# Two-layer relational graph convolution with residual and layer norm in raw Bass: setup of the feature-major aggregation buffer and the phases that use it

A Trainium2 kernel in raw Bass, reviewed for correctness before it was run.

## The reference

~~~python
import numpy as np
import jax
import jax.numpy as jnp
def _softmax(x, axis=-1):
    return jax.nn.softmax(x, axis=axis)
def _gelu(x):
    return jax.nn.gelu(x, approximate=True)
def _silu(x):
    return jax.nn.silu(x)
def _sigmoid(x):
    return jax.nn.sigmoid(x)
def _layernorm(x, axis=-1, eps=1e-05):
    m = jnp.mean(x, axis=axis, keepdims=True)
    v = jnp.var(x, axis=axis, keepdims=True)
    return (x - m) / jnp.sqrt(v + eps)
def _scatter_add(tgt, idx, src, axis=0):
    return tgt.at[idx].add(src)
def _segment_sum(src, seg, n):
    return jax.ops.segment_sum(src, seg, n)
kernel_name = 'mk_gnn_resnorm_d1_gnn_r8_859a8e'
def setup_inputs(seed: int=0):
    np.random.seed(seed)
    _w = jnp.asarray
    def _rec_inputs():
        import jax
        import jax.numpy as jnp
        _gk = jax.random.key(seed)
        x = -0.0003713 + 1 * jax.random.normal(jax.random.fold_in(_gk, 1), (12500, 128), jnp.float32)
        src = jax.random.randint(jax.random.fold_in(_gk, 2), (200000,), 0, 12500, jnp.int32)
        dst = jax.random.randint(jax.random.fold_in(_gk, 3), (200000,), 0, 12500, jnp.int32)
        _o = jnp.argsort(dst, stable=True)
        src = src[_o]
        dst = dst[_o]
        edge_type_8 = jax.random.randint(jax.random.fold_in(_gk, 12), (200000,), 0, 8, jnp.int32)
        return (x, src, dst, edge_type_8)
    x, src, dst, edge_type_8 = _rec_inputs()
    def _L0_gnn_setup():
        import jax, jax.numpy as jnp
        import numpy as np
        N_NODES = 12500
        N_EDGES = 200000
        HIDDEN = 128
        N_REL = 8
        N_BASES = 8
        N_LAYERS = 2
        def _rgcn_conv(x, src, dst, et, basis, comp, root, bias):
            W = jnp.einsum('rb,bio->rio', comp, basis)
            xw = jnp.einsum('ni,rio->nro', x, W)
            msgs = xw[src, et]
            seg = dst * N_REL + et
            summed = jax.ops.segment_sum(msgs, seg, num_segments=N_NODES * N_REL)
            cnt = jax.ops.segment_sum(jnp.ones((msgs.shape[0],), x.dtype), seg, num_segments=N_NODES * N_REL)
            mean = summed / jnp.maximum(cnt, 1.0)[:, None]
            agg = mean.reshape(N_NODES, N_REL, HIDDEN).sum(axis=1)
            return agg + x @ root + bias
        key = jax.random.key(seed)
        ks = jax.random.split(key, 8)
        x = jax.random.normal(ks[0], (N_NODES, HIDDEN), dtype=jnp.float32)
        edge_index = jax.random.randint(ks[1], (2, N_EDGES), 0, N_NODES, dtype=jnp.int64)
        edge_type = jax.random.randint(ks[2], (N_EDGES,), 0, N_REL, dtype=jnp.int64)
        s = 1.0 / np.sqrt(HIDDEN)
        basis = jax.random.normal(ks[3], (N_LAYERS, N_BASES, HIDDEN, HIDDEN), dtype=jnp.float32) * s
        comp = jax.random.normal(ks[4], (N_LAYERS, N_REL, N_BASES), dtype=jnp.float32) * (1.0 / np.sqrt(N_BASES))
        root = jax.random.normal(ks[5], (N_LAYERS, HIDDEN, HIDDEN), dtype=jnp.float32) * s
        bias = jnp.zeros((N_LAYERS, HIDDEN), dtype=jnp.float32)
        return {'x': x, 'edge_index': edge_index, 'edge_type': edge_type, 'basis': basis, 'comp': comp, 'root': root, 'bias': bias}
    _L0_gnn_all = _L0_gnn_setup()
    _L0_gnn_in = {k: v for k, v in _L0_gnn_all.items() if k in ('basis', 'comp', 'root', 'bias')}
    del _L0_gnn_all
    return {'x': x, 'src': src, 'dst': dst, 'edge_type_8': edge_type_8, 'L0_gnn_basis': _L0_gnn_in['basis'], 'L0_gnn_comp': _L0_gnn_in['comp'], 'L0_gnn_root': _L0_gnn_in['root'], 'L0_gnn_bias': _L0_gnn_in['bias']}
def reference(x, src, dst, edge_type_8, L0_gnn_basis, L0_gnn_comp, L0_gnn_root, L0_gnn_bias):
    import jax
    import jax.numpy as jnp
    def _L0_gnn_ref(x, edge_index, edge_type, basis, comp, root, bias):
        import jax, jax.numpy as jnp
        import numpy as np
        N_NODES = 12500
        N_EDGES = 200000
        HIDDEN = 128
        N_REL = 8
        N_BASES = 8
        N_LAYERS = 2
        def _rgcn_conv(x, src, dst, et, basis, comp, root, bias):
            W = jnp.einsum('rb,bio->rio', comp, basis)
            xw = jnp.einsum('ni,rio->nro', x, W)
            msgs = xw[src, et]
            seg = dst * N_REL + et
            summed = jax.ops.segment_sum(msgs, seg, num_segments=N_NODES * N_REL)
            cnt = jax.ops.segment_sum(jnp.ones((msgs.shape[0],), x.dtype), seg, num_segments=N_NODES * N_REL)
            mean = summed / jnp.maximum(cnt, 1.0)[:, None]
            agg = mean.reshape(N_NODES, N_REL, HIDDEN).sum(axis=1)
            return agg + x @ root + bias
        src, dst = (edge_index[0], edge_index[1])
        h = x
        for l in range(N_LAYERS):
            h_new = _rgcn_conv(h, src, dst, edge_type, basis[l], comp[l], root[l], bias[l])
            h_new = jax.nn.relu(h_new)
            h = h_new + h
        return h
    edge_index = jnp.stack([src, dst])
    x = _layernorm(x + _L0_gnn_ref(x, edge_index, edge_type_8, L0_gnn_basis, L0_gnn_comp, L0_gnn_root, L0_gnn_bias), axis=-1)
    return x
_drawn_inputs = setup_inputs
def setup_inputs(seed=0):
    import zlib
    import numpy as np
    out = dict(_drawn_inputs(seed))
    spreads = {'L0_gnn_bias': (0.0, 0.1)}
    factors = {}
    for name, (base, spread) in spreads.items():
        noise = np.random.default_rng([zlib.crc32(name.encode()), seed]).standard_normal(out[name].shape)
        drawn = base * np.exp(spread * noise) if base else spread * noise
        out[name] = jnp.asarray(drawn.astype(out[name].dtype))
    for name, factor in factors.items():
        out[name] = (out[name] * factor).astype(out[name].dtype)
    return out
~~~

## The kernel before

This version read memory that it had not written, or went out of bounds:

~~~text
RuntimeError: Attempt to read data for sbuf tensor aggT (id: 7) accessed memory that's partially uninitialized
~~~

~~~python
import numpy as np
import concourse.bass as bass
from concourse import mybir
from concourse.alu_op_type import AluOpType as ALU
from contextlib import ExitStack
F32 = mybir.dt.float32
I32 = mybir.dt.int32
ACT = mybir.ActivationFunctionType
P = 128
EPS = 1e-5
def build(nc, x, srcT, src_tail, dst, et, basis, comp, root, bias, out):
    N, H = x.shape
    E = dst.shape[0]
    LAYERS, RELS, BASES = comp.shape
    TILES = -(-E // P)
    FULL = E // P
    WIN = P // RELS
    WINDOWS = -(-N // WIN)
    BATCH = 8
    BATCHES = -(-(TILES + WINDOWS - 1) // BATCH)
    GROUPS = -(-BATCHES * BATCH // P)
    RING = 96
    HALF = RING // 2
    FLIGHT = 16
    LAG = RING - FLIGHT
    ROUNDS = TILES // RING
    REST = TILES - ROUNDS * RING
    assert REST <= HALF and ROUNDS >= 4
    ROWS = 125
    COLS = E // ROWS
    BLK = COLS // 64
    assert ROWS * COLS == E and COLS % 64 == 0 and E % 64 == 0
    TROWS = -(-TILES // P)
    TLAST = TILES - (TROWS - 1) * P
    CH = 512
    CHUNKS = -(-N // CH)
    SPAN = 8
    assert SPAN * P >= P + WINDOWS
    BIG = 100000.0
    def width(c):
        return min(CH, N - c * CH)
    def parts(c):
        return [(k, min(P, width(c) - k)) for k in range(0, width(c), P)]
    pairs = nc.dram_tensor("pairs", (TILES, 2 * P), F32).ap()
    h1_rows = nc.dram_tensor("h1_rows", (N, H), F32).ap()
    step_tile = nc.dram_tensor("step_tile", (GROUPS * P, 2), I32).ap()
    step_col = nc.dram_tensor("step_col", (GROUPS * P, 1), I32).ap()
    OFF0 = 15
    tile_step = nc.dram_tensor("tile_step", (16 + TROWS * P, 1), I32).ap()
    with ExitStack() as ctx:
        def sb(name, shape, dt=F32):
            return ctx.enter_context(nc.sbuf_tensor(name, shape, dt))
        def sem(name):
            return ctx.enter_context(nc.semaphore(name))
        hT = sb("hT", [P, N])
        aggT = sb("aggT", [P, (WINDOWS + 1) * WIN])
        ring = sb("ring", [P, RING * P])
        relnorm = sb("relnorm", [P, 2, GROUPS * P])
        W = sb("W", [P, LAYERS, RELS * H])
        onehot = sb("onehot", [P, 2 * BATCH, P])
        S = sb("S", [P, 2, BATCH * P])
        rows = sb("rows", [P, 2 * BATCH, P])
        iota = rows[:, 0:SPAN, :].rearrange("p k c -> p (k c)")
        seg_order = sb("seg_order", [P, P])
        ident = sb("ident", [P, P])
        ones = sb("ones", [P, P])
        part = sb("part", [P, 1])
        step_no = sb("step_no", [P, GROUPS])
        tile_base = sb("tile_base", [P, TROWS])
        rootW = sb("rootW", [P, LAYERS, H])
        biasT = sb("biasT", [P, LAYERS])
        compB = sb("compB", [P, LAYERS * RELS * BASES])
        idx = sb("idx", [P, 2, HALF], I32)
        idx_rest = sb("idx_rest", [P, REST], I32)
        sched_i = sb("sched_i", [TROWS, P], I32)
        before = sb("before", [TROWS, TROWS])
        carry = sb("carry", [TROWS, 1])
        offT = sb("offT", [P, TROWS])
        one_dd = sb("one_dd", [P, TROWS, 2])
        found = sb("found", [P, GROUPS, 2])
        tmpg = sb("tmpg", [P, 3, GROUPS])
        win128 = sb("win128", [P, GROUPS])
        idxg = sb("idxg", [P, GROUPS], I32)
        stile = sb("stile", [P, GROUPS, 2], I32)
        scol = sb("scol", [P, GROUPS], I32)
        pair_in = sb("pair_in", [P, 2, 2, 2, 64])
        rel_in = sb("rel_in", [P, 2, 2, P])
        pad_pair = sb("pad_pair", [1, 2, 64])
        first_last = sb("first_last", [P, 4])
        ends = sb("ends", [P, 2 * RELS])
        bounds = sb("bounds", [P, 4 * RELS])
        init = sb("init", [P, 2 * RELS])
        stats = sb("stats", [P, 2, 4, 6])
        moments = sb("moments", [P, 2, 4, 2])
        rstd = sb("rstd", [P, 2, 3, 4])
        epsc = sb("epsc", [P, 1])
        bank = [ctx.enter_context(nc.psum_tensor(f"bank{i}", [P, 512], F32)) for i in range(8)]
        a = 0
        def carve(n):
            nonlocal a
            v = aggT[0:ROWS, a:a + n]
            a += n
            return v
        dst_f = carve(COLS + 2)
        et_f = carve(COLS)
        keep = carve(COLS + 1)
        pair_f = carve(2 * COLS)
        count = carve(COLS)
        mine = carve(COLS)
        dst_i, et_i = dst_f.bitcast(I32), et_f.bitcast(I32)
        total = dst_f[:, 0:COLS]
        pair_v = pair_f.rearrange("p (b t k) -> p b t k", t=2, k=64)
        key = pair_v[:, :, 0, :]
        tile_nodes = aggT[0:TROWS, a:a + 2 * P].bitcast(I32).rearrange("p (k j) -> p k j", k=2)
        tile_win = aggT[0:TROWS, a + 2 * P:a + 4 * P].rearrange("p (k j) -> p k j", k=2)
        sched = aggT[0:TROWS, a + 4 * P:a + 8 * P].rearrange("p (k j) -> p k j", k=4)
        assert a + 8 * P <= aggT.shape[1]
        spare = relnorm[:, :, :].rearrange("p t s -> p (t s)")
        MASKS = 12
        mask = hT[:, 0:MASKS * SPAN * P].rearrange("p (b s) -> p b s", b=MASKS)
        diag = spare[:, 0:8 * P].rearrange("p (k c) -> p k c", c=P)
        at = 8 * P
        boundT = spare[0:RELS, at:at + 4 * P].rearrange("p (k c) -> p k c", k=4)
        runT = spare[0:RELS, at + 4 * P:at + 8 * P].rearrange("p (k c) -> p k c", k=4)
        assert at + 8 * P <= 2 * GROUPS * P
        basis_sb = onehot[:, :, :].rearrange("p (l b) o -> p l b o", l=LAYERS)
        x_in = S[:, :, :].rearrange("p a (b c) -> p (a b) c", b=2)
        rows_out = x_in
        final_x = onehot[:, :, :].rearrange("p (a b) o -> p a (b o)", a=4)
        iota_done, const_done = sem("iota_done"), sem("const_done")
        cleared = sem("cleared")
        tiles_in, edges_in, weights_in, rest_in = sem("tiles_in"), sem("edges_in"), sem("weights_in"), sem("rest_in")
        x_loaded = [sem(f"x_loaded{k}") for k in range(4)]
        x_turned, x_kept = sem("x_turned"), sem("x_kept")
        diag_made, diag_used, w_summed, w_kept = sem("diag_made"), sem("diag_used"), sem("w_summed"), sem("w_kept")
        dve_step = sem("dve_step")
        to_pe, from_pe = sem("sched_to_pe"), sem("sched_from_pe")
        mask_made, mask_used = sem("mask_made"), sem("mask_used")
        sched_ready, tables_out = sem("sched_ready"), sem("tables_out")
        bounds_to_pe, bounds_from_pe = sem("bounds_to_pe"), sem("bounds_from_pe")
        pairs_ready, pairs_out = sem("pairs_ready"), sem("pairs_out")
        pair_got = [sem(f"pair_got{k}") for k in range(2)]
        rel_made, table_turned, table_kept = sem("rel_made"), sem("table_turned"), sem("table_kept")
        h1_made, h1_turned, h1_kept = sem("h1_made"), sem("h1_turned"), sem("h1_kept")
        h1_out = [sem(f"h1_out{k}") for k in range(4)]
        h2_made, h2_turned, v_made, ln_ready, ln_done = (sem("h2_made"), sem("h2_turned"), sem("v_made"),
                                                         sem("ln_ready"), sem("ln_done"))
        var_ready, std_ready = sem("var_ready"), sem("std_ready")
        x_again = [sem(f"x_again{k}") for k in range(4)]
        out_done = [sem(f"out_done{k}") for k in range(4)]
        class Layer:
            def __init__(self, n):
                self.n = n
                self.got = [sem(f"got{k}_{n}") for k in range(FLIGHT)]
                self.idx_in = [sem(f"idx_in{k}_{n}") for k in range(2)]
                self.landed = sem(f"landed_{n}")
                self.root_made = sem(f"root_made_{n}")
                self.agg_ready = sem(f"agg_ready_{n}")
                self.onehots = sem(f"onehots_{n}")
                self.weighted = sem(f"weighted_{n}")
                self.scattered = sem(f"scattered_{n}")
                self.s_kept = sem(f"s_kept_{n}")
                self.projected = sem(f"projected_{n}")
                self.added = sem(f"added_{n}")
        layers = [Layer(n) for n in range(LAYERS)]
        def move_rows(eng, dram, sbuf, c, to_dram, done):
            whole = width(c) // P * P
            for lo, n, w in ((0, P, whole), (whole, width(c) - whole, width(c) - whole)):
                if w:
                    d = dram[c * CH + lo:c * CH + lo + w, :].rearrange("(t p) f -> p t f", p=n)
                    s = sbuf[0:n, lo:lo + w // n * H].rearrange("p (t f) -> p t f", f=H)
                    eng.dma_start(*((d, s) if to_dram else (s, d))).then_inc(done, 16)
        def store_rows(eng, dram, sbuf, c, done):
            move_rows(eng, dram, sbuf, c, True, done)
        def moves(c):
            return (width(c) >= P) + (width(c) % P > 0)
        def stores(k, upto=CHUNKS):
            return sum(moves(c) for c in range(k, upto, 4))
        def keep_w(act, q):
            act.wait_ge(w_summed, q + 1)
            nc.scalar.activation(W[:, q // 2, q % 2 * 512:(q % 2 + 1) * 512], bank[4 + q % 2][:], ACT.Copy).then_inc(w_kept, 1)
        def over_batches(eng, body):
            for b in range(4):
                body(b, b, b >= 2)
            turns = BATCHES // 4
            with eng.Fori(1, turns) as i:
                for u in range(4):
                    body(i * 4 + u, u, True)
            for b in range(turns * 4, BATCHES):
                body(b, b % 4, True)
        def norm(dve, v, c, link):
            q, x_v = c % 2, final_x[:, c % 4]
            dve.wait_ge(h2_turned, c + 1)
            dve.wait_ge(x_again[c % 4], 16 * stores(c % 4, c + 1))
            if c >= 2:
                dve.wait_ge(ln_done, c - 1)
            for k, n in parts(c):
                last = v.tensor_tensor(x_v[0:n, k:k + H], x_v[0:n, k:k + H], bank[q][0:n, k:k + H], ALU.add)
            last.then_inc(v_made, 1)
            dve.wait_ge(v_made, c + 1)
            for i, (k, n) in enumerate(parts(c)):
                if n < P:
                    link(v.memset(moments[:, q, i, :], 1.0))
                link(v.bn_stats(stats[0:n, q, i, :], x_v[0:n, k:k + H]))
            for i, (k, n) in enumerate(parts(c)):
                ins = v.bn_aggr(moments[0:n, q, i, :], stats[0:n, q, i, :])
            m = len(parts(c))
            link(ins)
            dve.sem_inc(var_ready, 1)
            dve.wait_ge(std_ready, c + 1)
            link(v.reciprocal(rstd[:, q, 1, 0:m], rstd[:, q, 0, 0:m]))
            link(v.scalar_tensor_tensor(rstd[:, q, 2, 0:m], moments[:, q, 0:m, 0], -1.0, rstd[:, q, 1, 0:m],
                                        ALU.mult, ALU.mult))
            dve.sem_inc(ln_ready, 1)
        block = ctx.enter_context(nc.Block())
        @block.gpsimd
        def _(pool):
            g = nc.gpsimd
            g.memset(idx_rest[:], 0)
            g.memset(ones[:], 1.0)
            g.iota(part[:], pattern=[[0, 1]], base=0, channel_multiplier=1, allow_small_or_imprecise_dtypes=True)
            g.iota(iota, pattern=[[1, SPAN * P]], base=0, channel_multiplier=0, allow_small_or_imprecise_dtypes=True)
            g.iota(seg_order[:].rearrange("p (r n) -> p r n", r=RELS), pattern=[[1, RELS], [RELS, WIN]], base=0,
                   channel_multiplier=0, allow_small_or_imprecise_dtypes=True)
            g.iota(step_no[:], pattern=[[P, GROUPS]], base=0, channel_multiplier=1, allow_small_or_imprecise_dtypes=True)
            g.iota(tile_base[:], pattern=[[P, TROWS]], base=0, channel_multiplier=0, allow_small_or_imprecise_dtypes=True)
            g.drain().then_inc(iota_done, 1)
            def gather(L, table, slot, index):
                g.indirect_dma_start(out=ring[:, slot * P:(slot + 1) * P], out_offset=None, in_=table,
                                     in_offset=bass.IndirectOffsetOnAxis(ap=index, axis=0)
                                     ).then_inc(L.got[slot % FLIGHT], 16)
            def turn(L, table, t):
                for slot in range(RING):
                    if slot % HALF == 0:
                        pool.wait_ge(L.idx_in[slot // HALF], 16 * (t + 1))
                        pool.nop(nofuse=True)
                    if isinstance(t, int) and t == 0:
                        if slot >= FLIGHT:
                            pool.wait_ge(L.landed, slot - FLIGHT + 1)
                    else:
                        pool.wait_ge(L.landed, t * RING + (slot - FLIGHT + 1))
                        pool.nop(nofuse=True)
                    gather(L, table, slot, idx[:, slot // HALF, slot % HALF:slot % HALF + 1])
            for L, table in zip(layers, (x, h1_rows)):
                if L.n == 1:
                    for k in range(4):
                        pool.wait_ge(h1_out[k], 16 * stores(k))
                turn(L, table, 0)
                if L.n == 0:
                    pool.wait_ge(sched_ready, 1)
                    pool.wait_ge(pairs_out, 32)
                    for k in range(GROUPS):
                        if k >= 2:
                            pool.wait_ge(rel_made, k - 1)
                        g.indirect_dma_start(out=pair_in[:, k % 2].rearrange("p b t k -> p (b t k)"), out_offset=None,
                                             in_=pairs, in_offset=bass.IndirectOffsetOnAxis(ap=idxg[:, k:k + 1], axis=0)
                                             ).then_inc(pair_got[k % 2], 16)
                with pool.Fori(1, ROUNDS) as t:
                    turn(L, table, t)
                pool.wait_ge(rest_in, 32)
                for slot in range(REST):
                    pool.wait_ge(L.landed, ROUNDS * RING + slot - FLIGHT + 1)
                    gather(L, table, slot, idx_rest[:, slot:slot + 1])
        @block.sync
        def _(sp):
            def load_idx(L, chunk, k):
                sp.dma_start(idx[:, k], srcT[:, bass.ds(chunk * HALF, HALF)]).then_inc(L.idx_in[k], 16)
            load_idx(layers[0], 0, 0)
            load_idx(layers[0], 1, 1)
            sp.wait_ge(cleared, 1)
            with nc.allow_non_contiguous_dma(reason="one element of each tile of edges"):
                def nodes_at(first, rows, cols, to):
                    span = dst[first:first + rows * cols * P].rearrange("(t j k) -> t j k", j=cols, k=P)
                    sp.dma_start(to, span[:, :, 0]).then_inc(tiles_in, 16)
                t = TROWS - 1
                nodes_at(0, t, P, tile_nodes[0:t, 0, :])
                nodes_at(t * P * P, 1, TLAST - 1, tile_nodes[t:t + 1, 0, 0:TLAST - 1])
                sp.dma_start(tile_nodes[t:t + 1, 0, TLAST - 1:TLAST],
                             dst[(TILES - 1) * P:(TILES - 1) * P + 1].rearrange("(a b) -> a b", a=1)).then_inc(tiles_in, 16)
                nodes_at(P - 1, 1, P - 1, tile_nodes[0:1, 1, 1:P])
                nodes_at(P * P - 1, t - 1, P, tile_nodes[1:t, 1, :])
                nodes_at(t * P * P - 1, 1, TLAST - 1, tile_nodes[t:t + 1, 1, 0:TLAST - 1])
                sp.dma_start(tile_nodes[t:t + 1, 1, TLAST - 1:TLAST],
                             dst[(TILES - 1) * P - 1:(TILES - 1) * P].rearrange("(a b) -> a b", a=1)).then_inc(tiles_in, 16)
                sp.wait_ge(cleared, 2)
                sp.dma_start(dst_i[:, 1:COLS + 1], dst.rearrange("(p c) -> p c", c=COLS)).then_inc(edges_in, 16)
                sp.dma_start(dst_i[1:ROWS, 0:1], dst[COLS - 1:E - 1].rearrange("(p c) -> p c", c=COLS)[:, 0:1]
                             ).then_inc(edges_in, 16)
                sp.dma_start(dst_i[0:ROWS - 1, COLS + 1:COLS + 2], dst[COLS:E].rearrange("(p c) -> p c", c=COLS)[:, 0:1]
                             ).then_inc(edges_in, 16)
                sp.dma_start(et_i, et.rearrange("(p c) -> p c", c=COLS)).then_inc(edges_in, 16)
                sp.wait_ge(iota_done, 1)
                sp.dma_start(idx_rest[:, 0:REST - 1], srcT[:, ROUNDS * RING:FULL]).then_inc(rest_in, 16)
                sp.dma_start(idx_rest[0:E - FULL * P, REST - 1:REST], src_tail.rearrange("(p a) -> p a", a=1)
                             ).then_inc(rest_in, 16)
            def pass_on(L, i, n, free):
                if free:
                    _, done = nc.values_load_multi_w_load_instructions(
                        tile_step[bass.ds(i - LAG + 16, FLIGHT), :].rearrange("k a -> a k"),
                        engines=[mybir.EngineType.SP], min_val=1, max_val=GROUPS * P)
                up_to = i + FLIGHT if isinstance(i, int) else sp.snap(i + FLIGHT)
                for k in range(n):
                    if free:
                        sp.wait_ge(L.weighted, done[k])
                    sp.wait_ge(L.got[k], up_to)
                    sp.sem_inc(L.landed, 1)
            def turn(L, t, reload=(True, True), first=False):
                for half in range(2):
                    for k in range(HALF // FLIGHT):
                        at = half * HALF + k * FLIGHT
                        if first and at == LAG:
                            sp.wait_ge(tables_out, 48)
                        pass_on(L, t * RING + at, FLIGHT, not first or at >= LAG)
                    if reload[half]:
                        load_idx(L, 2 * t + 2 + half, half)
            for L in layers:
                turn(L, 0, first=True)
                with sp.Fori(1, ROUNDS - 1) as t:
                    turn(L, t)
                turn(L, ROUNDS - 1, reload=(False, False))
                for i in range(0, REST, FLIGHT):
                    pass_on(L, ROUNDS * RING + i, min(FLIGHT, REST - i), True)
                if L.n == 0:
                    load_idx(layers[1], 0, 0)
                    load_idx(layers[1], 1, 1)
                    for c in range(CHUNKS):
                        sp.wait_ge(h1_kept, c + 1)
                        store_rows(sp, h1_rows, rows_out[:, c % 4], c, h1_out[c % 4])
            for c in range(CHUNKS):
                sp.wait_ge(ln_done, c + 1)
                store_rows(sp, out, rows_out[:, c % 4], c, out_done[c % 4])
            for k in range(4):
                sp.wait_ge(out_done[k], 16 * stores(k))
        @block.scalar
        def _(act):
            s = nc.scalar
            for c in range(4):
                move_rows(act, x, x_in[:, c], c, False, x_loaded[c])
            act.dma_start(basis_sb, basis.rearrange("l b i o -> i l b o")).then_inc(weights_in, 16)
            act.dma_start(rootW[:], root.rearrange("l i o -> i l o")).then_inc(weights_in, 16)
            act.dma_start(compB[:], comp.rearrange("l r b -> (l r b)").rearrange("(a n) -> a n", a=1)
                          .to_broadcast([P, LAYERS * RELS * BASES])).then_inc(weights_in, 16)
            with nc.allow_non_contiguous_dma(reason="bias by feature"):
                act.dma_start(biasT[:], bias.rearrange("l o -> o l")).then_inc(weights_in, 16)
            for c in range(CHUNKS):
                act.wait_ge(x_turned, c + 1)
                s.activation(hT[:, c * CH:c * CH + width(c)], bank[c % 2][:, 0:width(c)], ACT.Copy).then_inc(x_kept, 1)
                if c + 4 < CHUNKS:
                    move_rows(act, x, x_in[:, c % 4], c + 4, False, x_loaded[c % 4])
            act.wait_ge(sched_ready, 1)
            with nc.allow_non_contiguous_dma(reason="tables by step"):
                act.dma_start(tile_step[OFF0:OFF0 + TROWS * P, :].rearrange("(t j) a -> t (j a)", j=P), sched_i[:]
                              ).then_inc(tables_out, 16)
                act.dma_start(step_tile.rearrange("(g p) c -> p g c", p=P), stile[:]).then_inc(tables_out, 16)
                act.dma_start(step_col.rearrange("(g p) a -> p (g a)", p=P), scol[:]).then_inc(tables_out, 16)
            act.wait_ge(weights_in, 64)
            for n in range(LAYERS * RELS * BASES):
                if n >= 8:
                    act.wait_ge(diag_used, n - 7)
                s.activation(diag[:, n % 8], ident[:], ACT.Copy, scale=compB[:, n:n + 1]).then_inc(diag_made, 1)
                if n % 32 == 31 and n >= 63:
                    keep_w(act, n // 32 - 1)
            keep_w(act, LAYERS * 2 - 1)
            act.wait_ge(pairs_ready, 1)
            flat = pairs.rearrange("t k -> (t k)")
            act.dma_start(flat[0:2 * E].rearrange("(p c) -> p c", p=ROWS), pair_f).then_inc(pairs_out, 16)
            act.dma_start(flat[2 * E:TILES * 2 * P].rearrange("(a c) -> a c", a=1), pad_pair[:].rearrange("a t k -> a (t k)")
                          ).then_inc(pairs_out, 16)
            for k in range(GROUPS):
                act.wait_ge(table_turned, k + 1)
                s.activation(relnorm[:, :, k * P:(k + 1) * P], bank[6 + k % 2][:, 0:2 * P].rearrange("p (t s) -> p t s", t=2),
                             ACT.Copy).then_inc(table_kept, 1)
            def keep_half(L, b, u, half):
                act.wait_ge(L.scattered, b * BATCH + (half + 1) * BATCH // 2)
                if half == 0 and (not isinstance(b, int) or b >= 2):
                    act.wait_ge(L.projected, b - 1)
                s.activation(S[:, u % 2, half * 512:(half + 1) * 512], bank[2 * (u % 2) + half][:], ACT.Copy
                             ).then_inc(L.s_kept, 1)
            def weigh_batch(L, b, u, late):
                _, v = nc.values_load_multi_w_load_instructions(
                    step_tile[bass.ds(b * BATCH, BATCH), :].rearrange("(a s) c -> a (s c)", a=1),
                    engines=[mybir.EngineType.Activation], min_val=0, max_val=(RING - 1) * P)
                for k in range(BATCH):
                    act.wait_ge(L.landed, v[2 * k])
                    act.nop(nofuse=True)
                    if late:
                        act.wait_ge(L.scattered, (b - 2) * BATCH + k + 1)
                    s.activation(rows[:, u % 2 * BATCH + k, :], ring[:, bass.ds(v[2 * k + 1], P)], ACT.Copy,
                                 scale=relnorm[:, 1, bass.ds(b * BATCH + k, 1)]).then_inc(L.weighted, 1)
                    if k % 4 == 3 and (not isinstance(b, int) or b >= 1):
                        keep_half(L, b - 1, (u + 3) % 4, k // 4)
            for L in layers:
                act.wait_ge(pairs_out if L.n == 0 else h1_made, 32 if L.n == 0 else CHUNKS)
                act.wait_ge(tables_out, 48)
                for c in range(CHUNKS):
                    act.wait_ge(L.root_made, c + 1)
                    s.activation(aggT[:, c * CH:c * CH + width(c)], bank[c % 2][:, 0:width(c)], ACT.Identity,
                                 bias=biasT[:, L.n:L.n + 1]).then_inc(L.agg_ready, 1)
                over_batches(act, lambda b, u, late: weigh_batch(L, b, u, late))
                for half in range(2):
                    keep_half(L, BATCHES - 1, (BATCHES - 1) % 4, half)
                if L.n == 0:
                    for c in range(CHUNKS):
                        act.wait_ge(h1_turned, c + 1)
                        if c >= 4:
                            act.wait_ge(h1_out[c % 4], 16 * stores(c % 4, c))
                        for k, n in parts(c):
                            last = s.activation(rows_out[0:n, c % 4, k:k + H], bank[c % 2][0:n, k:k + H], ACT.Copy)
                        last.then_inc(h1_kept, 1)
            for c in range(4):
                move_rows(act, x, final_x[:, c], c, False, x_again[c])
            for c in range(CHUNKS):
                np_ = len(parts(c))
                act.wait_ge(var_ready, c + 1)
                s.activation(rstd[:, c % 2, 0, 0:np_], moments[:, c % 2, 0:np_, 1], ACT.Sqrt, bias=epsc[:]).then_inc(std_ready, 1)
                act.wait_ge(ln_ready, c + 1)
                if c >= 4:
                    act.wait_ge(out_done[c % 4], 16 * stores(c % 4, c))
                for i, (k, n) in enumerate(parts(c)):
                    last = s.activation(rows_out[0:n, c % 4, k:k + H], final_x[0:n, c % 4, k:k + H], ACT.Identity,
                                        bias=rstd[0:n, c % 2, 2, i:i + 1], scale=rstd[0:n, c % 2, 1, i:i + 1])
                last.then_inc(ln_done, 1)
                if c + 4 < CHUNKS:
                    act.wait_ge(ln_done, c + 1)
                    move_rows(act, x, final_x[:, c % 4], c + 4, False, x_again[c % 4])
        @block.tensor
        def _(pe):
            t = nc.tensor
            pe.wait_ge(const_done, 1)
            pe.wait_ge(to_pe, 1)
            t.matmul(bank[2][0:TROWS, 0:1], before[:], sched[:, 1, P - 1:P], start=True, stop=True).then_inc(from_pe, 1)
            pe.wait_ge(to_pe, 2)
            t.transpose(bank[2][:, 0:TROWS], sched[:, 2, :], ident[0:TROWS, 0:TROWS])
            t.transpose(bank[2][:, TROWS:2 * TROWS], sched[:, 0, :], ident[0:TROWS, 0:TROWS]).then_inc(from_pe, 1)
            pe.wait_ge(iota_done, 1)
            for k in range(GROUPS):
                if k < TROWS:
                    pe.wait_ge(mask_made, k + 1)
                for i in range(min(k + 1, TROWS)):
                    m = mask[:, i % MASKS, (k - i) * P:(k - i + 1) * P] if k - i < SPAN else ones[:]
                    last = t.matmul(bank[3][:, 2 * k:2 * k + 2], m, one_dd[:, i, :], start=(i == 0),
                                    stop=(i == min(k, TROWS - 1)))
                last.then_inc(mask_used, 1)
            for c in range(CHUNKS):
                pe.wait_ge(x_loaded[c % 4], 16 * stores(c % 4, c + 1))
                if c >= 2:
                    pe.wait_ge(x_kept, c - 1)
                for k, n in parts(c):
                    last = t.transpose(bank[c % 2][:, k:k + n], x_in[0:n, c % 4, k:k + H], ident[0:n, 0:n])
                last.then_inc(x_turned, 1)
            pe.wait_ge(bounds_to_pe, 1)
            for k in range(4):
                last = t.transpose(bank[2][0:RELS, k * P:k * P + ROWS], bounds[0:ROWS, k * RELS:(k + 1) * RELS],
                                   ident[0:ROWS, 0:ROWS])
            last.then_inc(bounds_from_pe, 1)
            pe.wait_ge(bounds_to_pe, 2)
            for k in range(2):
                last = t.transpose(bank[2][0:ROWS, k * RELS:(k + 1) * RELS], runT[:, k, 0:ROWS], ident[0:RELS, 0:RELS])
            last.then_inc(bounds_from_pe, 1)
            for n in range(LAYERS * RELS * BASES):
                pe.wait_ge(diag_made, n + 1)
                l, r, b = n // (RELS * BASES), n // BASES % RELS, n % BASES
                q = 2 * l + r // 4
                if n % 32 == 0 and q >= 2:
                    pe.wait_ge(w_kept, q - 1)
                last = t.matmul(bank[4 + q % 2][:, r % 4 * H:(r % 4 + 1) * H], diag[:, n % 8], basis_sb[:, l, b, :],
                                start=(b == 0), stop=(b == BASES - 1))
                last.then_inc(diag_used, 1)
                if n % 32 == 31:
                    pe.wait_ge(diag_used, n + 1)
                    pe.sem_inc(w_summed, 1)
            for k in range(GROUPS):
                pe.wait_ge(rel_made, k + 1)
                if k >= 2:
                    pe.wait_ge(table_kept, k - 1)
                t.transpose(bank[6 + k % 2][:, 0:P], rel_in[:, k % 2, 0], ident[:])
                t.transpose(bank[6 + k % 2][:, P:2 * P], rel_in[:, k % 2, 1], ident[:]).then_inc(table_turned, 1)
            def scatter(L, b, u, late):
                if late:
                    pe.wait_ge(L.s_kept, 2 * b - 2)
                for k in range(BATCH):
                    pe.wait_ge(L.weighted, b * BATCH + k + 1)
                    pe.wait_ge(L.onehots, b * BATCH + k + 1)
                    at = u % 2 * BATCH + k
                    t.matmul(bank[2 * (u % 2) + k // 4][:, k % 4 * P:(k % 4 + 1) * P], rows[:, at, :], onehot[:, at, :],
                             start=True, stop=True).then_inc(L.scattered, 1)
            def project(L, b, u, lots):
                pe.wait_ge(L.s_kept, 2 * b + 2)
                if lots:
                    pe.wait_ge(L.added, (b - 3) * BATCH)
                for r in range(RELS):
                    last = t.matmul(bank[4 + u % 4][:, 0:BATCH * WIN], W[:, L.n, r * H:(r + 1) * H],
                                    S[:, u % 2, :].rearrange("p (k r n) -> p k r n", r=RELS, n=WIN)[:, :, r, :],
                                    start=(r == 0), stop=(r == RELS - 1))
                last.then_inc(L.projected, 1)
            for L in layers:
                for c in range(CHUNKS):
                    if L.n == 0 and c < 2:
                        pe.wait_ge(x_kept, CHUNKS)
                    if L.n == 1 and c < 2:
                        pe.wait_ge(h1_kept, CHUNKS - 1 + c)
                    if c >= 2:
                        pe.wait_ge(L.agg_ready, c - 1)
                    t.matmul(bank[c % 2][:, 0:width(c)], rootW[:, L.n, :], hT[:, c * CH:c * CH + width(c)],
                             start=True, stop=True).then_inc(L.root_made, 1)
                pe.wait_ge(L.agg_ready, CHUNKS)
                pe.wait_ge(w_kept, 2 * LAYERS)
                def body(b, u, late):
                    scatter(L, b, u, late)
                    if not isinstance(b, int) or b >= 1:
                        project(L, b - 1, (u + 3) % 4, not isinstance(b, int) or b >= 5)
                over_batches(pe, body)
                project(L, BATCHES - 1, (BATCHES - 1) % 4, True)
                made, turned, kept = ((h1_made, h1_turned, h1_kept) if L.n == 0 else (h2_made, h2_turned, v_made))
                for c in range(CHUNKS):
                    pe.wait_ge(made, c + 1)
                    if c >= 2:
                        pe.wait_ge(kept, c - 1)
                    for k, n in parts(c):
                        last = t.transpose(bank[c % 2][0:n, k:k + H], hT[:, c * CH + k:c * CH + k + n], ident[:])
                    last.then_inc(turned, 1)
        @block.vector
        def _(dve):
            v = nc.vector
            chain = [0]
            def link(ins):
                chain[0] += 1
                ins.then_inc(dve_step, 1)
                dve.wait_ge(dve_step, chain[0])
            link(v.memset(tile_nodes, 0))
            dve.sem_inc(cleared, 1)
            v.memset(dst_i[:, 0:1], N + 1)
            link(v.memset(dst_i[:, COLS + 1:COLS + 2], N + 1))
            dve.sem_inc(cleared, 1)
            v.memset(pad_pair[:, 0, :], -1.0)
            v.memset(pad_pair[:, 1, :], 0.0)
            v.memset(epsc[:], EPS)
            v.memset(runT, 0.0)
            dve.wait_ge(iota_done, 1)
            v.tensor_scalar(ident[:], iota[:, 0:P], part[:], None, ALU.is_equal)
            link(v.tensor_scalar(before[:], iota[0:TROWS, 0:TROWS], part[0:TROWS], None, ALU.is_gt))
            dve.sem_inc(const_done, 1)
            dve.wait_ge(tiles_in, 7 * 16)
            link(v.tensor_scalar(tile_nodes, tile_nodes, WIN.bit_length() - 1, None, ALU.logical_shift_right))
            link(v.tensor_copy(tile_win, tile_nodes))
            link(v.memset(tile_win[0:1, 1, 0:1], -1.0))
            link(v.scalar_tensor_tensor(sched[:, 0, :], tile_win[:, 0, :], -1.0, tile_win[:, 1, :], ALU.add, ALU.subtract))
            link(v.tensor_tensor_scan(sched[:, 1, :], ones[0:TROWS, :], sched[:, 0, :], 0.0, ALU.mult, ALU.add))
            dve.sem_inc(to_pe, 1)
            dve.wait_ge(from_pe, 1)
            link(v.tensor_copy(carry[:], bank[2][0:TROWS, 0:1]))
            link(v.tensor_scalar(sched[:, 3, :], sched[:, 1, :], carry[:], None, ALU.add))
            link(v.tensor_tensor(sched[:, 2, :], tile_win[:, 0, :], sched[:, 3, :], ALU.subtract))
            link(v.tensor_copy(sched_i[:], sched[:, 2, :]))
            dve.sem_inc(to_pe, 1)
            dve.wait_ge(from_pe, 2)
            v.tensor_scalar(tmpg[:, 0, 0:1], part[:], float(TLAST), BIG, ALU.is_ge, ALU.mult)
            v.memset(one_dd[:, :, 0], 1.0)
            v.tensor_copy(one_dd[:, :, 1], bank[2][:, TROWS:2 * TROWS])
            link(v.tensor_tensor(offT[:], bank[2][:, 0:TROWS], tile_base[:], ALU.subtract))
            link(v.tensor_tensor(offT[:, TROWS - 1:TROWS], offT[:, TROWS - 1:TROWS], tmpg[:, 0, 0:1], ALU.add))
            for i in range(TROWS):
                if i >= MASKS:
                    dve.wait_ge(mask_used, i - MASKS + SPAN)
                w = min(SPAN, GROUPS - i) * P
                v.tensor_scalar(mask[:, i % MASKS, 0:w], iota[:, 0:w], offT[:, i:i + 1], None, ALU.is_ge).then_inc(mask_made, 1)
            dve.wait_ge(edges_in, 64)
            v.tensor_tensor(keep, dst_i[:, 1:COLS + 2], dst_i[:, 0:COLS + 1], ALU.is_equal)
            v.tensor_scalar(first_last[0:ROWS, 0:1], dst_i[:, 1:2], float(RELS), None, ALU.mult)
            v.tensor_scalar(first_last[0:ROWS, 1:2], dst_i[:, COLS:COLS + 1], float(RELS), None, ALU.mult)
            link(v.scalar_tensor_tensor(key, dst_i[:, 1:COLS + 1].rearrange("p (b k) -> p b k", k=64), float(RELS),
                                        et_i.rearrange("p (b k) -> p b k", k=64), ALU.mult, ALU.add))
            dve.wait_ge(mask_used, GROUPS)
            link(v.tensor_copy(found[:], bank[3][:, 0:2 * GROUPS].rearrange("p (g c) -> p g c", c=2)))
            tile1 = found[:, :, 0]
            link(v.tensor_tensor(tmpg[:, 0, :], found[:, :, 1], step_no[:], ALU.add))
            v.tensor_scalar(win128[:], tmpg[:, 0, :], float(P), None, ALU.mult)
            v.tensor_scalar(scol[:], tmpg[:, 0, :], float(WINDOWS), float(WIN), ALU.min, ALU.mult)
            v.tensor_scalar(idxg[:], tile1, -1.0, None, ALU.add)
            v.tensor_copy(stile[:, :, 0], tile1)
            link(v.tensor_scalar(tmpg[:, 1, :], tile1, -1.0, None, ALU.add))
            for k in range(1, ROUNDS + 1):
                link(v.tensor_scalar(tmpg[:, 2, :], tile1, float(k * RING + 1), float(RING), ALU.is_ge, ALU.mult))
                link(v.tensor_tensor(tmpg[:, 1, :], tmpg[:, 1, :], tmpg[:, 2, :], ALU.subtract))
            link(v.tensor_scalar(stile[:, :, 1], tmpg[:, 1, :], float(P), None, ALU.mult))
            dve.sem_inc(sched_ready, 1)
            v.tensor_scalar(ends[0:ROWS, 0:RELS], iota[0:ROWS, 0:RELS], first_last[0:ROWS, 0:1], None, ALU.add)
            link(v.tensor_scalar(ends[0:ROWS, RELS:], iota[0:ROWS, 0:RELS], first_last[0:ROWS, 1:2], None, ALU.add))
            mine_v = mine.rearrange("p (b k) -> p b k", k=64)
            for r in range(2 * RELS):
                link(v.tensor_scalar(mine_v, key, ends[0:ROWS, r:r + 1], 0.0, ALU.is_equal, ALU.add,
                                     accum_out=bounds[0:ROWS, r:r + 1]))
            link(v.tensor_tensor(first_last[0:ROWS, 2:3], first_last[0:ROWS, 0:1], first_last[0:ROWS, 1:2], ALU.is_equal))
            v.tensor_scalar(bounds[0:ROWS, 2 * RELS:3 * RELS], ones[0:ROWS, 0:RELS], first_last[0:ROWS, 2:3], keep[:, 0:1],
                            ALU.mult, ALU.mult)
            link(v.tensor_scalar(bounds[0:ROWS, 3 * RELS:], ones[0:ROWS, 0:RELS], first_last[0:ROWS, 2:3],
                                 keep[:, COLS:COLS + 1], ALU.mult, ALU.mult))
            dve.sem_inc(bounds_to_pe, 1)
            dve.wait_ge(bounds_from_pe, 1)
            link(v.tensor_copy(boundT[:, :, 0:ROWS], bank[2][0:RELS, :].rearrange("p (k c) -> p k c", k=4)[:, :, 0:ROWS]))
            v.tensor_tensor_scan(runT[:, 2, 0:ROWS], boundT[:, 2, 0:ROWS], boundT[:, 1, 0:ROWS], 0.0, ALU.mult, ALU.add)
            link(v.tensor_tensor_scan(runT[:, 3, 0:ROWS][:, ::-1], boundT[:, 3, 0:ROWS][:, ::-1],
                                      boundT[:, 0, 0:ROWS][:, ::-1], 0.0, ALU.mult, ALU.add))
            v.tensor_copy(runT[:, 0, 1:ROWS], runT[:, 2, 0:ROWS - 1])
            link(v.tensor_tensor(runT[:, 1, 0:ROWS - 1], runT[:, 2, 0:ROWS - 1], runT[:, 3, 1:ROWS], ALU.add))
            dve.sem_inc(bounds_to_pe, 1)
            dve.wait_ge(bounds_from_pe, 2)
            link(v.tensor_copy(init[0:ROWS, :], bank[2][0:ROWS, 0:2 * RELS]))
            for r in range(RELS):
                link(v.tensor_scalar(mine, et_i, float(r), None, ALU.is_equal))
                link(v.tensor_tensor_scan(total, keep[:, 0:COLS], mine, init[0:ROWS, r:r + 1], ALU.mult, ALU.add))
                link(v.tensor_tensor_scan(total[:, ::-1], keep[:, 1:COLS + 1][:, ::-1], total[:, ::-1],
                                          init[0:ROWS, RELS + r:RELS + r + 1], ALU.mult, ALU.max))
                link(v.scalar_tensor_tensor(count if r == 0 else mine, et_i, float(r), total, ALU.is_equal, ALU.mult))
                if r:
                    link(v.tensor_tensor(count, count, mine, ALU.add))
            link(v.tensor_scalar(count, count, 1.0, None, ALU.max))
            link(v.reciprocal(pair_v[:, :, 1, :], count.rearrange("p (b k) -> p b k", k=64)))
            dve.sem_inc(pairs_ready, 1)
            for k in range(GROUPS):
                dve.wait_ge(pair_got[k % 2], 16 * (k // 2 + 1))
                if k >= 2:
                    dve.wait_ge(table_turned, k - 1)
                v.tensor_copy(rel_in[:, k % 2, 1].rearrange("p (b k) -> p b k", b=2), pair_in[:, k % 2, :, 1, :])
                v.tensor_scalar(rel_in[:, k % 2, 0].rearrange("p (b k) -> p b k", b=2), pair_in[:, k % 2, :, 0, :],
                                win128[:, k:k + 1], None, ALU.subtract).then_inc(rel_made, 1)
            dve.wait_ge(table_kept, GROUPS)
            dve.wait_ge(tables_out, 48)
            dve.wait_ge(w_kept, 2 * LAYERS)
            def one_step(L, b, u, k, late):
                if late:
                    dve.wait_ge(L.scattered, (b - 2) * BATCH + k + 1)
                st = bass.ds(b * BATCH + k, 1)
                v.tensor_scalar(onehot[:, u % 2 * BATCH + k, :], seg_order[:], relnorm[:, 0, st], None, ALU.is_equal
                                ).then_inc(L.onehots, 1)
            def add_step(L, b, u, k, col, first):
                if k == 0:
                    dve.wait_ge(L.projected, b + 1)
                if not first:
                    dve.wait_ge(L.added, b * BATCH + k)
                to = aggT[:, bass.ds(col, WIN)]
                v.tensor_tensor(to, to, bank[4 + u % 4][:, k * WIN:(k + 1) * WIN], ALU.add).then_inc(L.added, 1)
            def columns(b):
                _, cols = nc.values_load_multi_w_load_instructions(
                    step_col[bass.ds(b * BATCH, BATCH), :].rearrange("s a -> a s"), engines=[mybir.EngineType.DVE],
                    min_val=0, max_val=WINDOWS * WIN)
                return cols
            AFTER = 3
            for L in layers:
                dve.wait_ge(L.agg_ready, CHUNKS)
                def body(b, u, late):
                    adding = not isinstance(b, int) or b >= AFTER
                    if adding:
                        cols = columns(b - AFTER)
                    for k in range(BATCH):
                        one_step(L, b, u, k, late)
                        if adding:
                            add_step(L, b - AFTER, (u - AFTER) % 4, k, cols[k],
                                     isinstance(b, int) and b == AFTER and k == 0)
                over_batches(dve, body)
                for b in range(BATCHES - AFTER, BATCHES):
                    cols = columns(b)
                    for k in range(BATCH):
                        add_step(L, b, b % 4, k, cols[k], False)
                dve.wait_ge(L.added, BATCHES * BATCH)
                made = h1_made if L.n == 0 else h2_made
                for c in range(CHUNKS):
                    w = slice(c * CH, c * CH + width(c))
                    v.scalar_tensor_tensor(hT[:, w], aggT[:, w], 0.0, hT[:, w], ALU.max, ALU.add).then_inc(made, 1)
                    if L.n == 1 and c >= 1:
                        norm(dve, v, c - 1, link)
            norm(dve, v, CHUNKS - 1, link)
def kernel(x, src, dst, edge_type_8, L0_gnn_basis, L0_gnn_comp, L0_gnn_root, L0_gnn_bias):
    import concourse.bacc as bacc
    from concourse.bass_utils import run_bass_kernel_spmd
    src = np.asarray(src)
    full = src.shape[0] // P * P
    arrays = {
        "x": np.asarray(x),
        "srcT": np.ascontiguousarray(src[:full].reshape(-1, P).T),
        "src_tail": np.ascontiguousarray(src[full:]),
        "dst": np.asarray(dst), "et": np.asarray(edge_type_8),
        "basis": np.asarray(L0_gnn_basis), "comp": np.asarray(L0_gnn_comp),
        "root": np.asarray(L0_gnn_root), "bias": np.asarray(L0_gnn_bias),
    }
    arrays = {k: np.ascontiguousarray(a) for k, a in arrays.items()}
    nc = bacc.Bacc("TRN2", target_bir_lowering=False, num_devices=1)
    args = [nc.dram_tensor(k, a.shape, mybir.dt.from_np(a.dtype), kind="ExternalInput").ap() for k, a in arrays.items()]
    out = nc.dram_tensor("out", arrays["x"].shape, F32, kind="ExternalOutput").ap()
    build(nc, *args, out)
    r = run_bass_kernel_spmd(nc, [arrays], core_ids=[0])
    return r.results[0]["out"]
~~~

## The change

The kernel walks the sorted edges as a staircase of (tile, 16-node window) steps. It gathers the source rows of each tile, and for each step it weights them, scatters them by one-hot matmul, projects them by relation and adds the result into `aggT`. `aggT` is padded past the N real nodes so that the last, partly filled window and the surplus steps have somewhere to add. This version gives those padding columns a defined value of zero during Vector setup, so every read-modify-write in the accumulation loop starts from written memory.

~~~diff
--- before.py
+++ after.py
@@ -534,8 +534,9 @@
             dve.sem_inc(cleared, 1)
             v.memset(pad_pair[:, 0, :], -1.0)
             v.memset(pad_pair[:, 1, :], 0.0)
             v.memset(epsc[:], EPS)
+            v.memset(aggT[:, N:], 0.0)
             v.memset(runT, 0.0)
             dve.wait_ge(iota_done, 1)
             v.tensor_scalar(ident[:], iota[:, 0:P], part[:], None, ALU.is_equal)
             link(v.tensor_scalar(before[:], iota[0:TROWS, 0:TROWS], part[0:TROWS], None, ALU.is_gt))
~~~

## The check

The check is the build for the chip, then a run in the instruction-level simulator with its race detector on. The run must end, and the outputs must be finite and agree with the reference within bounds. The ways it can end:

A. it passes
B. a data race: two accesses to the same memory (SBUF, PSUM or DRAM) that nothing orders, a PSUM bank conflict among them
C. a semaphore race: a wait that different increments can meet, or an increment or clear that is not ordered with a wait and can change what the wait sees
D. deadlock or hang: instructions wait on each other for ever, whether the build finds the cycle, the simulator stops, or the run times out
E. NaN or inf turns up in an output or on the way
F. wrong values: finite, but they differ from the reference by more than the check allows
G. a read of memory that was never written or still holds another tile's data, or an access out of bounds
H. the build refuses the kernel: no space, an operand or instruction that the hardware rules do not allow, or a check of the builder such as low-precision accumulation
I. the chip stops the program with an error

## The review, before the run

**Sizes.** N = 12500, WIN = 16, WINDOWS = 782, so `aggT` has 783·16 = 12528 columns. TILES = 1563, steps = 1563 + 782 − 1 = 2344, BATCHES = 293 exactly, and CHUNKS = 25 (24 of 512 columns, then one of 212).

**The new memset.** `aggT[:, N:]` is columns 12500..12527.
- Root activations write only 0..12499. Window 781 adds into 12496..12511. Surplus steps clamp to `WINDOWS * WIN` = 12512 and touch 12512..12527. The memset covers exactly the unwritten part.
- The scratch carved out of `aggT` ends at 11203 + 8·128 = 12227, so nothing overlaps it.
- Only Vector touches the tail. The memset is not linked, but later linked instructions of the same in-order engine follow it. `epsc` and `ident` are ordered the same way.
- In layer 1 the tail keeps layer 0's sums. They are finite, and `hT[:, w]` never reads past N.
- Surplus steps carry negative relative keys, so their one-hots are zero.

**Accumulation loop.** These counts close.
- `got[k]` gains 16 per group of FLIGHT, matching `i + FLIGHT`.
- Ring reuse waits on `weighted` against the next tile's first step.
- `added` reaches 2344 before `hT` is updated.

**Between the layers.** The earlier error probably came from the last window's add, late in layer 0, so the code after it deserves fresh study.
- PE transposes h1 into `bank[c % 2]`, and banks 0..3 are free because the last `project` waited for every `s_kept`.
- `rows_out` aliases `S`. ACT writes it after `h1_turned`, which follows the last project in PE order.
- Stores wait on `h1_kept`, and slot reuse waits on `h1_out`.
- Pool waits for every `h1_out` before it gathers from `h1_rows`.

**Least trusted place: PE starting layer 1's root matmuls.** The guard is `pe.wait_ge(h1_kept, CHUNKS - 1 + c)` for c < 2.
- c = 0 waits for 24, c = 1 for 25.
- The transposes used `bank[c % 2]`. With 25 chunks the last one, chunk 24, is in bank 0, and chunk 23 is in bank 1.
- ACT raises `h1_kept` to 24 after copying chunk 23. Chunk 24's copy out of bank 0 is the 25th increment.
- Root matmul c = 0 writes `bank[0][:, 0:512]` with `start=True` after only 24. The guard would suit an even CHUNKS; here it is one short.

No other wait helps. PE's own transposes of chunk 24 needed only `h1_kept >= 23`. The `agg_ready` wait starts at c = 2. Layer 0's version waits for `x_kept, CHUNKS` on both banks, so it is sound.

On the clock, PE turns chunk 24 while ACT copies chunk 23. The 24th increment then releases PE to write bank 0 just as ACT starts its two reads of `bank[0][0:n, k:k + H]`. That is an unordered PE write against an ACT read in the same bank and partitions. The Trainium skill's PSUM page says such a pair is not arbitrated and raises a collision error. If ACT loses, the last 212 rows of `h1_rows` hold root products instead of h1.

**Final norm.**
- The `v_made`, `ln_done` and `x_again` counts close.
- The short last part gets `memset(moments, 1.0)` before `bn_aggr`, so Sqrt reads only written values.
- `final_x` aliases `onehot`, and is loaded after ACT has waited for all of `scattered`.

**Build.** The added line is an ordinary fp32 SBUF memset over existing space.

Chances: A 7%, B 82%, C 2%, D 2%, E 1%, F 3%, G 2%, H 0.5%, I 0.5%.

Forecast: B.

## The result

The version failed with a data race.

~~~text
PsumBankConflict: PSUM bank conflict (core 0): Activation READ(bank0) and the earlier PE WRITE(bank0) both use PSUM bank 0, partitions 0-31, and nothing orders them: the earlier instruction is PE instruction #5254 and engine Activation is only synchronized with PE instructions through #5253. Two engines may not access one 2048-byte PSUM bank within the same 32-partition quadrant at the same time, reads included and whether or not their bytes overlap (here partitions 0-127 on PE and 0-127 on Activation): the bank is one single-ported RAM per partition and the hardware does not arbitrate. On trn2 the NEFF runs to completion and NRT reports TRAINIUM_NC_ERROR_TYPE_PSUM_COLLISION (NRT_EXEC_COMPLETED_WITH_ERR, code 1004), a colliding read can return corrupted data and a colliding Activation or DVE write is mostly dropped; measured for every pairing of a PE write, an Activation read or write and a DVE read or write in one block, clean across quadrants and across banks. Order the two with a semaphore wait, or put them on different banks. (neuron-cc's scheduler fences such pairs, in a pass concourse does not run; Tile serializes the accesses to each PSUM bank.)
Prior Instruction I-15510 :  PE Matmult wait:S[h1_kept]>=24 out=[dt.float32@bank0_set:[[512, 128], [1, 512]]] in=[dt.float32@hT_set:[[12500, 128], [1, 512]], dt.float32@rootW_set+128:[[256, 128], [1, 128]]] start_tensor_calc=True stop_tensor_calc=True tile_size=(128, 128) tile_position=(0, 0)  update:S[root_made_1]++1
Current Instruction I-11661 : ACT Activation wait:S[h1_out0]>=96 out=[dt.float32@S_set:[[2048, 128], [1, 128]]] in=[dt.float32@bank0_set:[[512, 128], [1, 128]], 0, 1, 0] func=ActivationFunctionType.Copy 
~~~

## The repair

A later version passed the same check. Against the failing version:

~~~diff
--- before.py
+++ after.py
@@ -298,11 +298,10 @@
                     _, done = nc.values_load_multi_w_load_instructions(
                         tile_step[bass.ds(i - LAG + 16, FLIGHT), :].rearrange("k a -> a k"),
                         engines=[mybir.EngineType.SP], min_val=1, max_val=GROUPS * P)
-                up_to = i + FLIGHT if isinstance(i, int) else sp.snap(i + FLIGHT)
                 for k in range(n):
+                    sp.wait_ge(L.got[k], i + FLIGHT)
                     if free:
                         sp.wait_ge(L.weighted, done[k])
-                    sp.wait_ge(L.got[k], up_to)
                     sp.sem_inc(L.landed, 1)
             def turn(L, t, reload=(True, True), first=False):
                 for half in range(2):
@@ -394,7 +393,7 @@
                 act.wait_ge(tables_out, 48)
                 for c in range(CHUNKS):
                     act.wait_ge(L.root_made, c + 1)
-                    s.activation(aggT[:, c * CH:c * CH + width(c)], bank[c % 2][:, 0:width(c)], ACT.Identity,
+                    s.activation(aggT[:, c * CH:c * CH + width(c)], bank[2 + c % 2][:, 0:width(c)], ACT.Identity,
                                  bias=biasT[:, L.n:L.n + 1]).then_inc(L.agg_ready, 1)
                 over_batches(act, lambda b, u, late: weigh_batch(L, b, u, late))
                 for half in range(2):
@@ -497,11 +496,9 @@
                 for c in range(CHUNKS):
                     if L.n == 0 and c < 2:
                         pe.wait_ge(x_kept, CHUNKS)
-                    if L.n == 1 and c < 2:
-                        pe.wait_ge(h1_kept, CHUNKS - 1 + c)
                     if c >= 2:
                         pe.wait_ge(L.agg_ready, c - 1)
-                    t.matmul(bank[c % 2][:, 0:width(c)], rootW[:, L.n, :], hT[:, c * CH:c * CH + width(c)],
+                    t.matmul(bank[2 + c % 2][:, 0:width(c)], rootW[:, L.n, :], hT[:, c * CH:c * CH + width(c)],
                              start=True, stop=True).then_inc(L.root_made, 1)
                 pe.wait_ge(L.agg_ready, CHUNKS)
                 pe.wait_ge(w_kept, 2 * LAYERS)
~~~

## Which parts matter

Each of these was run through the same check:

- only the part of the repair at lines 301 to 305 (from `up_to = i + FLIGHT if isinstance(i, int) else sp.snap(i + FLIGHT)`) of the failing version: failed with a data race, as before
- only the part of the repair at lines 397 to 397 (from `s.activation(aggT[:, c * CH:c * CH + width(c)], bank[c % 2][:, 0:width`) of the failing version: read memory that it had not written, or went out of bounds ("RuntimeError: Attempt to read data for psum tensor bank2 (id: 3) accessed memory that's partially uninitialized")
- only the part of the repair at lines 500 to 504 (from `if L.n == 1 and c < 2:`) of the failing version: gave wrong values ("output 0 (12500, 128): relative error 6.799e-01 (under 2e-2 is asked for); farthest at (9720, 86): 3.0250930786132812 for -2.0390830039978027")
- the repair without its part at lines 301 to 305 (from `up_to = i + FLIGHT if isinstance(i, int) else sp.snap(i + FLIGHT)`) of the failing version: passed the check
- the repair without its part at lines 397 to 397 (from `s.activation(aggT[:, c * CH:c * CH + width(c)], bank[c % 2][:, 0:width`) of the failing version: gave wrong values ("output 0 (12500, 128): relative error 6.799e-01 (under 2e-2 is asked for); farthest at (9720, 86): 3.0250930786132812 for -2.0390830039978027")
- the repair without its part at lines 500 to 504 (from `if L.n == 1 and c < 2:`) of the failing version: read memory that it had not written, or went out of bounds ("RuntimeError: Attempt to read data for psum tensor bank2 (id: 3) accessed memory that's partially uninitialized")

## Why

The fault is the layer-1 guard on the tensor engine:

`if L.n == 1 and c < 2:`
`    pe.wait_ge(h1_kept, CHUNKS - 1 + c)`

N = 12500 and CH = 512 give CHUNKS = 25, so the guard asks for 24 before root matmul c = 0 and 25 before c = 1. The h1 transposes and their Activation copies use `bank[c % 2]`. The last chunk, 24, is in bank 0 and chunk 23 is in bank 1. `h1_kept` = 24 means that chunks 0 to 23 have been copied out. It says nothing about chunk 24. Bank 0 needs 25 and bank 1 needs only 24, so the thresholds suit an even chunk count and are swapped for an odd one.

The order of events:
- PE transposes chunk 24 into bank 0, for which `pe.wait_ge(kept, c - 1)` asks only for 23, and raises `h1_turned` to 25.
- Activation finishes chunk 23 and raises `h1_kept` to 24.
- PE is released and issues `t.matmul(bank[c % 2][:, 0:width(c)], rootW[:, L.n, :], ...)` for c = 0 into all 512 columns of bank 0.
- Activation has still to copy chunk 24 out of bank 0.

Both printed instructions fit. The matmul has `wait:S[h1_kept]>=24`, `rootW_set+128` (layer 1) and the first 512 columns of `hT`, so it is c = 0. The read waits for `S[h1_out0]>=96`. `stores(0, 24)` counts chunks 0, 4, 8, 12, 16 and 20, which is 6, and 6 · 16 = 96. It is therefore a copy of chunk 24, and 128 columns over 128 partitions makes it the first of its two parts. Its wait on `h1_turned` orders Activation after the transposes, but not after the next PE write. That agrees with "synchronized with PE instructions through #5253" against a write at #5254.

The guard stood unchanged in the earlier version. That version stopped on `aggT`, whose padding columns are read by adds that must all finish (`dve.wait_ge(L.added, BATCHES * BATCH)`) before `h1_made` can rise, so it could not reach this point. The added memset removed that stop and has no part in the race.

**The repair.** Two lines work as a pair. The root matmul writes `bank[2 + c % 2]` and the Activation that fills `aggT` reads `bank[2 + c % 2]`. The faulty guard goes as well, because the h1 copies in banks 0 and 1 no longer share a bank with the root phase.

This is a cure. Banks 2 and 3 are free in layer 1 because the last `project` waited for `s_kept` = 2 · 292 + 2 = 586, all of layer 0's copies. In layer 0, Vector's reads of banks 2 and 3 precede its `rel_made` increments, for which PE has waited. Layer 1's scatters into bank 0 follow `pe.wait_ge(L.agg_ready, CHUNKS)`, and Activation raises that after its h1 copies. `hT` did not need the guard, since PE had already waited for every `h1_made`.

The runs show that both halves are needed:
- The Activation line alone, or with the `pass_on` edit, reads bank 2 where layer 0 never filled it.
- The PE lines alone, or with the `pass_on` edit, leave Activation reading old contents of banks 0 and 1, and the values are wrong.

The `pass_on` edit has nothing to do with the fault. Alone it leaves the race, and the repair without it passes.

A smaller change would be to wait for `h1_kept` = CHUNKS before c = 0 (not run). The evidence does not settle whether the failing version's values would also have been wrong, since the conflict ended the run.

## On a chip

The missing order is a hazard on a chip too. The Trainium skill's PSUM page says that a PE write and a ScalarE read overlapping in one bank and quadrant are not arbitrated, raise PSUM_COLLISION (status 1004) and can give the reader wrong data. By the code, if the matmul lands wholly before the copies, the last 212 rows stored to `h1_rows` are root products instead of h1, with no collision needed; no chip run is shown.

## The review in hindsight

The review was right, in place as well as letter. The deciding step was putting the real chunk count into both the guard and the bank index: "With 25 chunks the last one, chunk 24, is in bank 0, and chunk 23 is in bank 1", set against "c = 0 waits for 24, c = 1 for 25". It then checked that no other wait closed the gap: the transposes' 23 and the `agg_ready` wait that starts at c = 2. It also looked past the added memset to code that the earlier failure had kept from running.

One small flaw is in the timing. "The 24th increment then releases PE to write bank 0 just as ACT starts its two reads" leaves out `act.wait_ge(h1_out[c % 4], 16 * stores(c % 4, c))`, which holds chunk 24's copy until chunk 20's store is done. The tool prints that wait as `S[h1_out0]>=96`. It can delay the read further, so an outright overwrite, which the review also names with "If ACT loses", is a danger beside a collision. The verdict does not change.

## What to carry to other kernels

When two phases share ping-pong PSUM banks chosen by `c % 2`, work out with the real trip count which bank the last trip used. A threshold of the form `CHUNKS - 1 + c` is right for one parity only. When a change removes an early stop, trace the code that the stop kept from running, since faults there have not yet been tested. A move to other banks must change the writer and the reader together: each half alone failed here, with an uninitialised read or wrong values.
